# A change to a kernel

A Trainium2 kernel in Tile. Each change is traced through the code before it is run; then its result is given, and at the end why.

## The inputs

From the reference program:

~~~python
kernel_name = 'mk_macaron_d2_jaxref_r4_a1a2ec'
~~~

The reference program's inputs, by name, type and shape:

~~~text
L0_attn_x: float32 [8, 512, 256]
L0_attn_Wv: float32 [256, 256]
L0_attn_Wk: float32 [256, 256]
L0_attn_bk: float32 [256]
L0_attn_Wq: float32 [256, 256]
L0_attn_bq: float32 [256]
L0_attn_Wo: float32 [256, 256]
L0_ffn_w_gate: float32 [704, 256]
L0_ffn_w_up: float32 [704, 256]
L0_ffn_w_down: float32 [256, 704]
L1_attn_wq: float32 [256, 256]
L1_attn_aq: float32 [16, 256]
L1_attn_bq: float32 [256, 16]
L1_attn_wk: float32 [256, 256]
L1_attn_ak: float32 [16, 256]
L1_attn_bk: float32 [256, 16]
L1_attn_wv: float32 [256, 256]
L1_attn_av: float32 [16, 256]
L1_attn_bv: float32 [256, 16]
L1_attn_wo: float32 [256, 256]
L1_attn_ao: float32 [16, 256]
L1_attn_bo: float32 [256, 16]
L1_ffn_gamma_x: float32 [256]
L1_ffn_gamma_slot: float32 [256]
L1_ffn_slot_embeds: float32 [8, 128, 256]
L1_ffn_w1: float32 [256, 1024]
L1_ffn_w2: float32 [1024, 256]
~~~

## The kernel

This version passes the check below. Parts that the changes do not touch are left out, as marked.

~~~python
from contextlib import ExitStack
import numpy as np
import concourse.bacc as bacc
import concourse.bass as bass
import concourse.tile as tile
from concourse import mybir
from concourse._compat import with_exitstack
from concourse.bass_utils import run_bass_kernel_spmd
from concourse.masks import make_identity
FP = mybir.dt.float32
BF = mybir.dt.bfloat16
I32 = mybir.dt.int32
AF = mybir.ActivationFunctionType
ALU = mybir.AluOpType
AX = mybir.AxisListType
PSUM = bass.MemoryType.PSUM
P = 128
D = 256
KD = D // P
S = 512
NT = S // P
# ... lines 22 to 28 left out
SLOTS = 1024
NS = SLOTS // P
# ... lines 31 to 40 left out
NARROW = 6
XBUFS = 4
HIDS = 2
SLACK = 0.3
SHARE = {"front": 1.0, "back": 0.9, "experts": 1.15}
BEHIND = 60.0
# ... lines 47 to 53 stand in the diff
        self._nc = nc
        self.at = dict.fromkeys(("PE", "DVE", "ACT", "POOL", "SP"), 0.0)
        self._written, self._used = {}, {}
# ... lines 57 to 62 stand in the diff
        self.kept, self.fill = None, None
        self.tensor = _Engine(self, "PE", nc.tensor)
        self.vector = _Engine(self, "DVE", nc.vector)
        self.scalar = _Engine(self, "ACT", nc.scalar)
        self.gpsimd = _Engine(self, "POOL", nc.gpsimd)
        self.sync = _Engine(self, "SP", nc.sync)
    def used(self, t):
        return self._used.get(t.tensor.name, 0.0)
# ... lines 71 to 78 stand in the diff
        return [(x.tensor.name, k) for k in range(first // 512, last // 512 + 1)]
# ... lines 80 to 89 stand in the diff
    def emit(self, engine, op, call, args, kwargs):
        aps = [x for x in (*args, *kwargs.values()) if isinstance(x, bass.AP)]
        if engine == "DVE" and self.fill:
            while self.begins(engine, aps) > self.at[engine] + self.HOLE and self.fill():
                pass
        at, cost = self.begins(engine, aps), self.cost(engine, op, args, kwargs, aps)
        if self.shares(engine, op, aps):
            other = self.holds["POOL" if engine == "DVE" else "DVE"]
            for a, b in sorted(other):
                if a < at + cost and at < b:
                    at = b
            other[:] = [x for x in other if x[1] > at - 20.0]
            self.holds[engine].append((at, at + cost))
        cost *= self.slow(at, cost) if engine == "PE" else 1.0
        at += cost
# ... lines 105 to 112 stand in the diff
            for k in self._pieces(x):
                self._used[k] = (engine, at)
            self._used[x.tensor.name] = at
        call(*args, **kwargs)
    def shares(self, engine, op, aps):
        if engine == "DVE":
            ins = sum(x.tensor.name not in self.banks for x in aps[1:])
            return ins > 1 or (op == "tensor_scalar" and self.banks.isdisjoint(x.tensor.name for x in aps))
        return engine == "POOL" and len(aps) > 1
# ... lines 122 to 128 left out
        times = 1.0 if self.full else 2.0
        self.worked += cost * times
        return times
    def flush(self):
        kept, self.kept = self.kept, None
        for x in kept or ():
# ... lines 135 to 141 stand in the diff
                mode, took = None, 0.11
            else:
                out, lhs, rhs = aps[:3]
                n = int(np.prod(out.shape[1:])) / 1e3
                if rhs.dtype == BF:
                    mode, took = None, 0.02 + 0.42 * n
                else:
                    tiled = min(lhs.shape[0], lhs.shape[1]) <= 32
                    mode = lhs.shape if tiled else None
                    took = (1.67 * n + (0.2 if lhs.shape[0] <= 32 else 0.12)) / 4 if tiled else max(1.67 * n, 0.107)
# ... lines 152 to 159 left out
        if engine == "DVE":
            if op == "reciprocal":
                return 0.19 + 6.3 * n
            if op == "tensor_scalar" and "accum_out" not in kwargs and self.banks.isdisjoint(x.tensor.name for x in aps):
# ... lines 164 to 166 left out
class _Engine:
    def __init__(self, meter, name, engine):
        self._meter, self._name, self._engine = meter, name, engine
    def __getattr__(self, op):
        call = getattr(self._engine, op)
        def emit(*args, **kwargs):
# ... lines 173 to 176 left out
            if self._name != "PE" and m.kept is not None:
                m.kept.append((self._name, op, call, args, kwargs))
# ... lines 179 to 181 left out
class Lane:
    def __init__(self, name):
        self.name = name
        self.units = []
        self.gen = None
        self.banks, self.needs, self.token = "", (), False
        self.later = []
# ... lines 189 to 198 stand in the diff
    B = out.shape[0]
    const = ctx.enter_context(tc.tile_pool(name="const", bufs=1))
    xres = ctx.enter_context(tc.tile_pool(name="xres", bufs=1))
# ... lines 202 to 207 stand in the diff
    taken, kept = [], {}
    def take(kind, name, shape, keep=False):
        at, slot = free[kind].pop(0)
        t = psum.tile(shape, FP, tag=f"{kind}{slot}", name=name, bufs=1)
        nc.not_before(t, at)
        nc.banks.add(t.tensor.name)
        if keep:
            kept[name] = kind, slot, t
        else:
            taken.append((kind, slot, t))
        return t
    def pair(name):
        return take("p", name, [P, 2, 512])
    def one(name, keep=False):
        return take("o", name, [P, 512], keep)
    def drop(name):
        taken.append(kept.pop(name))
    def settle():
        for kind, slot, t in taken:
            free[kind].append((nc.used(t), slot))
            free[kind].sort()
        taken.clear()
    def wide(lane, name, *shape):
        return shaped(slab.tile([P, 1104], FP, tag=f"wide_{lane.name}", name=name, bufs=WIDE), shape)
    def narrow(lane, name, *shape):
        return shaped(slab.tile([P, 512], FP, tag=f"narrow_{lane.name}", name=name, bufs=NARROW), shape)
    def shaped(t, shape):
        n = int(np.prod(shape))
        if len(shape) == 1:
            return t[:, :n]
        if len(shape) == 2:
            return t[:, :n].rearrange("p (a b) -> p a b", b=shape[1])
        return t[:, :n].rearrange("p (a b c) -> p a b c", b=shape[1], c=shape[2])
    xs = {}
    def load_x(b):
        xs[b] = xres.tile([P, NT, D], FP, tag="x", name=f"x{b}", bufs=XBUFS)
        nc.sync.dma_start(out=xs[b], in_=a["L0_attn_x"][b].rearrange("(c p) d -> p c d", p=P))
    def store_x(b):
        nc.sync.dma_start(out=out[b].rearrange("(c p) d -> p c d", p=P), in_=xs.pop(b))
    def weight(name, shape, src, pool=const):
        t = pool.tile(shape, FP, tag=name, name=name)
        nc.sync.dma_start(out=t, in_=src)
        return t
    def rows(src):
        return src.rearrange("(c p) d -> p c d", p=P)
    ident = const.tile([P, P], FP, tag="ident", name="ident")
    make_identity(tc.nc, ident)
    identb = const.tile([P, P], BF, tag="identb", name="identb")
    nc.vector.tensor_copy(identb, ident)
    causalb = const.tile([P, 2, P], BF, tag="causalb", name="causalb")
    causalT = const.tile([P, P], FP, tag="causalT", name="causalT")
# ... lines 259 to 275 left out
    def normalise(lane, b, tiles, unit):
# ... lines 277 to 279 left out
        nm = f"{unit[:3]}_{b}_{len(numbers)}"
# ... lines 281 to 303 left out
        def norm():
            rstd = scale.pop()
            nsq = small.tile([P, NT], FP, tag="nsq", name=f"nsq_{nm}")[:, :n]
            nc.vector.tensor_tensor(nsq, rstd, rstd, ALU.mult)
            nc.vector.tensor_tensor(nsq, nsq, mv[:, :n, 1], ALU.mult)
            nc.vector.tensor_scalar(nsq, nsq, float(D), NORM_EPS**2, ALU.mult, ALU.max)
            rn = power(nsq, n, f"rn_{nm}")
            c = small.tile([P, NT], FP, tag="c", name=f"c_{nm}")[:, :n]
            nc.vector.scalar_tensor_tensor(c, rstd, float(D) ** 0.5, rn, ALU.mult, ALU.mult)
            scale.append(c)
        def rows_of_tile(k, t, y):
            nc.vector.tensor_scalar(
                y, xs[b][:, t, :], mv[:, k, 0:1], scale[0][:, k : k + 1], ALU.subtract, ALU.mult
            )
        steps = [(None, moments)] + [(None, norm)] * mixes
        for k, t in enumerate(tiles):
            ys[b].setdefault("tokens", []).append(("y", nm, t))
            steps.append((("y", nm, t), lambda k=k, t=t, y=ys[b][t]: rows_of_tile(k, t, y)))
        lane.later.append(Chain(steps))
# ... lines 323 to 326 left out
    def columns(lane, src, name):
        ps = pair(f"tr_{name}")
        for c in range(NT):
            for d in range(KD):
                nc.tensor.transpose(ps[:, d, c * P : (c + 1) * P], src[c][:, d * P : (d + 1) * P], ident)
        dst = wide(lane, f"yT_{name}", KD, S)
        nc.scalar.copy(dst, ps)
        return dst
    def quantise_steps(v, room, n, name, tiles):
        v3 = v.rearrange("p (n k) -> p n k", k=QBLK)
        big = room.bitcast(BF)
        t = {}
        def largest():
            t["scale"], t["rec"] = tiles(n, name)
            nc.vector.tensor_reduce(t["scale"], v3, AX.X, ALU.max, apply_absolute_value=True)
        def scales():
            nc.vector.tensor_scalar(t["scale"], t["scale"], -1.0 / 6.0, -1e-12, ALU.mult, ALU.min)
            nc.vector.reciprocal(t["rec"], t["scale"])
            nc.vector.tensor_scalar(t["rec"], t["rec"], -SHRINK, None, ALU.mult)
        def times(kind):
            nc.vector.tensor_tensor(v3, v3, t[kind].unsqueeze(2).to_broadcast([P, n, QBLK]), ALU.mult)
        def rounded(op):
            nc.vector.scalar_tensor_tensor(v, big, FLOOR, v, ALU.add, op)
        return [
            largest,
            scales,
            lambda: times("rec"),
            lambda: nc.scalar.activation(big, v, AF.Square, scale=STEEP),
            lambda: rounded(ALU.add),
            lambda: rounded(ALU.subtract),
            lambda: times("scale"),
        ]
# ... lines 359 to 364 stand in the diff
                small.tile([P, n], FP, tag=f"{kind}{n}_{lane.name}_{chain.place}", name=f"{kind}_{name}", bufs=1)
                for kind in ("scale", "rec")
            ]
        steps = quantise_steps(v, room, n, name, tiles)
        chain = Chain([(None, step) for step in steps[:-1]] + [(token, steps[-1])], needs, lane.places)
        lane.later.append(chain)
    def project(dst, yT, w, o):
        for d in range(KD):
            nc.tensor.matmul(dst, w[:, d, o * P : (o + 1) * P], yT[:, d, :], start=(d == 0), stop=(d == KD - 1))
    def project_tokens(dst, yT, w, tiles=range(NT)):
        for t in tiles:
            for d in range(KD):
                nc.tensor.matmul(
                    dst[:, t // 2, (t % 2) * D : (t % 2 + 1) * D],
# ... lines 379 to 385 left out
    w_in = const.tile([P, KD, 2 * FF], FP, tag="w_in", name="w_in")
    w_dn = const.tile([P, NFC, D], FP, tag="w_dn", name="w_dn")
    seT = const.tile([P, KD, SLOTS], FP, tag="seT", name="seT")
    w1g = const.tile([P, KD, HID], FP, tag="w1g", name="w1g")
    Wvo = const.tile([P, KD, D], FP, tag="Wvo", name="Wvo")
    dec = const.tile([P, S], FP, tag="dec", name="dec")
    half = const.tile([P, 2], FP, tag="half", name="half")
    mark = const.tile([P, 2], FP, tag="mark", name="mark")
    unmark = const.tile([P, 2], FP, tag="unmark", name="unmark")
    lora = {n: const.tile([P, KD, D], FP, tag=f"eff{n}", name=f"eff{n}") for n in "qkvo"}
    wt = {}
    def ffn_weights(prep):
        nw = 2 * FF // P
        full, rest = FF // P, FF % P
        gu = prep.tile([P, nw, D], FP, tag="gu", name="gu")
        wg, wu = a["L0_ffn_w_gate"], a["L0_ffn_w_up"]
        nc.sync.dma_start(out=gu[:, :full, :], in_=rows(wg[: full * P]))
        nc.sync.dma_start(out=gu[:rest, full, :], in_=wg[full * P :])
        nc.sync.dma_start(out=gu[rest:, full, :], in_=wu[: P - rest])
        nc.sync.dma_start(out=gu[:, full + 1 :, :], in_=rows(wu[P - rest :]))
        load_x(0)
        load_x(1)
        def room_of(n, name):
            return prep.tile([P, NT * D // 2], FP, tag="e", name=f"e_{name}", bufs=2)[:, : n // 2]
        def in_prep(n, name):
            return [prep.tile([P, n], FP, tag=f"{kind}{n}", name=f"{kind}_{name}") for kind in ("scale", "rec")]
# ... lines 412 to 422 left out
    def other_weights(lane, prep):
# ... lines 424 to 451 left out
        WvT = prep.tile([P, KD, D], FP, tag="WvT", name="WvT")
        ps = one("tr_wv")
        for d in range(KD):
            for c in range(KD):
                nc.tensor.transpose(
                    ps[:, d * D + c * P : d * D + (c + 1) * P], Wv[:, c, d * P : (d + 1) * P], ident
                )
        nc.scalar.copy(WvT, ps.rearrange("p (c d) -> p c d", c=KD))
        decls = prep.tile([P, NT - 1], FP, tag="decls", name="decls")
        for n in range(1, NT):
            nc.vector.tensor_scalar(decls[:, n - 1 : n], decl, DECAY ** ((n - 1) * P), None, ALU.mult)
# ... lines 463 to 467 left out
        ps = one("wvo")
        for c in range(KD):
            for d in range(KD):
                nc.tensor.matmul(
                    ps[:, c * D : (c + 1) * D],
                    WvT[:, d, c * P : (c + 1) * P],
# ... lines 474 to 478 left out
        for c0 in (0, 4):
            yield "p", (("w", "dnq", 0), ("w", "dnq", 1)), ("w", "dn", c0)
            ps = pair(f"dnt_{c0}")
            for c in range(c0, min(c0 + 4, NFC)):
                k = min(P, FF - c * P)
                for d in range(KD):
                    at = ps[:k, c // 2 % 2, (c % 2) * D + d * P : (c % 2) * D + (d + 1) * P]
                    nc.tensor.transpose(at, dn[:, d, c * P : c * P + k], ident)
            for c in range(c0, min(c0 + 4, NFC)):
                k = min(P, FF - c * P)
                nc.scalar.copy(w_dn[:k, c, :], ps[:k, c // 2 % 2, (c % 2) * D : (c % 2 + 1) * D])
        nc.vector.tensor_reduce(half, hmask.rearrange("p (r u) -> p u r", u=2), AX.X, ALU.add)
        id3 = ident.rearrange("p (r f) -> p f r", f=32)
        for u in range(2):
            nc.vector.tensor_reduce(mark[:, u : u + 1], id3[:, HD * (1 - u), :], AX.X, ALU.add)
        nc.vector.tensor_scalar(unmark, mark, -1.0, 1.0, ALU.mult, ALU.add)
        for n in "qkvo":
            wT, la, lb = parts[n]
            yield "o", (), None
            ps = one(f"lora_{n}")
            for d in range(KD):
                nc.tensor.matmul(ps[:, d * D : (d + 1) * D], la[:, d * P : (d + 1) * P], lb, start=True, stop=True)
            nc.vector.scalar_tensor_tensor(
                lora[n], ps.rearrange("p (c d) -> p c d", c=KD), 1.0 / RANK, wT, ALU.mult, ALU.add
            )
        yield "", (), None
        gxs = prep.tile([P, KD], FP, tag="gxs", name="gxs")
        nc.vector.tensor_tensor(gxs, gx, gs, ALU.mult)
# ... lines 507 to 513 stand in the diff
        rn = power(ss, NS, "rn_se")
        nc.vector.tensor_scalar(ss, rn, float(D) ** 0.5, None, ALU.mult)
        yield "", (), None
        for c in range(NS):
            nc.scalar.activation(se[:, c, :], se[:, c, :], AF.Copy, scale=ss[:, c : c + 1])
        for h in range(NS // NT):
            for d in range(KD):
                yield "o", (), None
                ps = one(f"se_{h}_{d}")
                for c in range(NT):
                    nc.tensor.transpose(
                        ps[:, c * P : (c + 1) * P], se[:, h * NT + c, d * P : (d + 1) * P], ident
                    )
                nc.scalar.activation(seT[:, d, h * S : (h + 1) * S], ps, AF.Copy, scale=gxs[:, d : d + 1])
    def ffn(lane, b, tag, after):
        nm = f"f{tag}_{b}"
        y = ys.pop(b)
        yTs, hs, hTs = {}, {}, {}
        def rows_quantised(t):
            needs = [k for k in y["tokens"] if k[2] == t]
            quantise_later(lane, y[t], y["room", t][:, : D // 2], D // QBLK, f"x_{nm}_{t}", ("x", nm, t), needs)
        def rows_turned(t):
            ps = one(f"tr_{nm}_{t}")
            for d in range(KD):
                nc.tensor.transpose(ps[:, d * P : (d + 1) * P], y[t][:, d * P : (d + 1) * P], ident)
            yTs[t] = y["room", t].rearrange("p (d t) -> p d t", d=KD)
            nc.scalar.copy(yTs[t], ps[:, : KD * P].rearrange("p (d t) -> p d t", d=KD))
        def gate_up(t, f):
            if f == 0:
                hs[t] = wide(lane, f"h_{nm}_{t}", 3, FH)
            h = hs[t][:, f, :]
            ps = pair(f"gu_{nm}_{t}_{f}")
# ... lines 546 to 555 left out
            nc.vector.tensor_tensor(h, h, ps[:, 1, :FH], ALU.mult)
            if f:
                flat = hs[t].rearrange("p u n -> p (u n)")
                quantise_later(lane, flat[:, :FF], flat[:, FF:], FF // QBLK, f"h_{nm}_{t}", ("h", nm, t))
        def hidden_turned(t):
            h = hs.pop(t).rearrange("p u n -> p (u n)")
            ps = pair(f"hTp_{nm}_{t}")
            for f in range(NFC):
                nc.tensor.transpose(ps[:, f // 4, (f % 4) * P : (f % 4 + 1) * P], h[:, f * P : (f + 1) * P], ident)
            hTs[t] = hT = wide(lane, f"hT_{nm}_{t}", NFC, P)
# ... lines 566 to 591 left out
    def retention(lane, b, after):
        nm = f"r_{b}"
# ... lines 594 to 597 left out
        for n in "kq":
            yield "p", (("yT", nm),), (n, nm)
            ps = pair(f"{n}_{nm}")
            kq[n] = wide(lane, f"{n}T_{nm}", KD, S)
            for o in range(KD):
                project(ps[:, o, :], yT, wt[n], o)
            for o in range(KD):
                nc.scalar.activation(kq[n][:, o, :], ps[:, o, :], AF.Sigmoid, bias=wt[f"b{n}"][:, o : o + 1])
        yield "p", (("yT", nm), ("w", "vo")), ("v", nm)
        ps = pair(f"v_{nm}")
        project_tokens(ps, yT, Wvo)
        v = wide(lane, f"v_{nm}", NT, D)
        nc.scalar.copy(v, tokens(ps))
        aT = {}
        for g in range(2):
            yield "p", (("k", nm), ("q", nm), ("w", "dec")), ("a", nm, g)
            ps = pair(f"a_{nm}_{g}")
            room = None
            for c in range(2):
                j = 2 * g + c
                w = S - j * P
# ... lines 619 to 626 left out
            for c in range(2):
                j = 2 * g + c
                w = S - j * P
                if j == 2:
                    room = narrow(lane, f"aT_{nm}_{g}", S)
                aT[j] = room[:, c * 2 * P : c * 2 * P + w] if g else narrow(lane, f"aT_{nm}_{g}_{c}", w)
                nc.vector.tensor_tensor(aT[j], ps[:, c, :w], dec[:, :w], ALU.mult)
        for g in range(NT // 2):
            yield "o", (("v", nm), ("a", nm, 0), ("a", nm, 1)), None
            ps = one(f"y_{nm}_{g}")
# ... lines 637 to 641 left out
                        v[:, j, :],
                        start=(j == 0),
                        stop=(j == i),
                    )
            xv = xs[b][:, 2 * g : 2 * g + 2, :]
            nc.vector.tensor_tensor(xv, xv, ps.rearrange("p (c d) -> p c d", c=2), ALU.add)
# ... lines 648 to 656 stand in the diff
        nm = f"m{tag}_{b}"
        begun.append((b, tag))
        y = ys.pop(b)
# ... lines 660 to 668 stand in the diff
                ps = pair(f"lt_{nm}_{g}")
                for c in range(2):
                    project(ps[:, c, :], yT, seT, 2 * g + c)
                for c in range(2):
                    j = 2 * g + c
# ... lines 674 to 761 stand in the diff
        nm = f"e{tag}_{b}"
        slTs, lg = held.pop((b, tag))
        proc = ep.tile([P, NS, W], FP, tag="proc", name=f"proc_{nm}")
        nc.gpsimd.memset(proc[:, :, D:], 2.0)
# ... lines 766 to 779 stand in the diff
                hid = ep.tile([P, 4, QS], FP, tag="hid", name=f"hid_{nm}_{q}_{m}", bufs=HIDS)
                nc.scalar.activation(hid, ps.rearrange("p u (c n) -> p (u c) n", c=2), AF.Gelu)
                hids.append(hid)
            if q == NQ - 1:
                drained.add((b, tag))
            yield "o", (("h", nm, q, 0), ("h", nm, q, 1)), ("p", nm, q)
            ps = one(f"p_{nm}_{q}")
            for n in range(NH):
                for c in range(2):
                    nc.tensor.matmul(
                        ps[:, c * D : (c + 1) * D],
                        hids[n // 4][:, n % 4, c * P : (c + 1) * P],
                        wt["2"][:, n, :],
                        start=(n == 0 and c == 0),
                        stop=(n == NH - 1 and c == 1),
# ... lines 795 to 801 stand in the diff
                    po[:, :W], lg[:, j, i * P : (i + 1) * P], proc[:, j, :], start=(j == 0), stop=(j == NS - 1)
                )
            rs = small.tile([P, 1], FP, tag="rsc", name=f"rs_{nm}_{i}")
            nc.vector.reciprocal(rs, po[:, D:W])
            xv = xs[b][:, i, :]
            nc.vector.scalar_tensor_tensor(xv, po[:, :D], rs, xv, ALU.mult, ALU.add)
        mixed.add((b, tag))
        if tag == 2:
            store_x(b)
    NG = HPT // 2
    VW = HD + 1
    def attention(lane, b, after):
        nm = f"a_{b}"
        y = ys.pop(b)
        va = wide(lane, f"va_{nm}", NT * HEADS * VW + 16)
        nc.gpsimd.memset(va, 1.0)
        yield "p", tuple(y["tokens"]), ("yT", nm)
        yT = columns(lane, y, nm)
        qv, kv = {}, {}
        def qk(o):
            ps = pair(f"qk_{nm}_{o}")
            project(ps[:, 0, :], yT, lora["q"], o)
            project(ps[:, 1, :], yT, lora["k"], o)
            for u in range(2):
                q_ = narrow(lane, f"qv_{nm}_{o}_{u}", S)
                k_ = narrow(lane, f"kv_{nm}_{o}_{u}", S)
                nc.scalar.activation(k_, ps[:, 1, :], AF.Identity, scale=unmark[:, u : u + 1], bias=mark[:, u : u + 1])
                nc.vector.tensor_scalar(q_, ps[:, 0, :], half[:, u : u + 1], None, ALU.mult)
# ... lines 830 to 833 left out
        ps = pair(f"v_{nm}")
        project_tokens(ps, yT, lora["v"])
        for u in range(2):
            for c in range(2):
                nc.scalar.copy(
# ... lines 839 to 843 left out
        cx = wide(lane, f"cx_{nm}", NT, D)
        def rows_of(r):
            return slice(32 * r, 32 * (r + 1))
        by_query = (((0, 0), (2, P)), ((3, 0),), ((1, 0),))
        by_key = (((0, 0),), ((1, 0), (3, S - P)), ((2, 0),))
        NK = len(by_key)
        def four(name, lhs, rhs, parts, mask, between=lambda: None):
            ps = [pair(f"{name}_{g}") for g in range(2)]
# ... lines 852 to 860 left out
            first, n = parts[0][3], len(parts)
            for r in range(NG):
                if n == 1:
                    at, m = bank[r][:, first : first + P], mask[:, 0, :]
                else:
                    step = (parts[1][3] - first) // P
# ... lines 867 to 873 left out
        def largest(n, k):
# ... lines 875 to 880 left out
            for g in range(2):
                for i, c in by_query[k]:
                    cols = nmx[u][:, i, :].rearrange("p (r f) -> p r f", f=32)
                    nc.vector.tensor_reduce(
# ... lines 885 to 888 left out
                        negate=True,
# ... lines 890 to 895 left out
        def weights(n, k, between=lambda: None):
            parts, end = [], 0
            for j, c in by_key[k]:
                end = c + S - j * P
                parts.append((slice(j * P, (j + 1) * P), slice(j * P, S), slice(c, end), c))
            return four(f"st_{nm}_{n}_{k}", kv[n], qv[n], parts, None, between), end
# ... lines 902 to 921 left out
        def tokens_again(n, ctxT):
# ... lines 923 to 927 left out
            rs = small.tile([P, NT, NG], FP, tag="rs16", name=f"rs_{nm}_{n}")
# ... lines 929 to 943 left out
        for n in range(N):
# ... lines 945 to 947 left out
            for k in range(NK):
                if k == 0:
                    yield "ppo", (("q", nm, n), ("v", nm)), ("st", nm, n, k)
                    ps, end = weights(n, k)
                    pc = one(f"c_{nm}_{n}", keep=True)
                else:
                    yield "pp", (("q", nm, n), ("st", nm, n, k - 1)), ("st", nm, n, k)
                    ps, end = weights(n, k, lambda: values(n, k - 1, pc, pT))
                pT = exponentials(n, k, ps, end)
# ... lines 957 to 962 left out
            yield "", (("st", nm, n, NK - 1), ("v", nm)), ("ctx", nm, n)
            values(n, NK - 1, pc, pT)
            ctxT = narrow(lane, f"ctx_{nm}_{n}", S)
            nc.scalar.copy(ctxT, pc)
            drop(f"c_{nm}_{n}")
            if n + 1 < N:
                yield "o", tuple(("s", nm, n + 1, k) for k in range(NK)), ("q", nm, n + 1)
                lower(n + 1)
        yield "o", (("ctx", nm, N - 1),), ("cx", nm, N - 1)
        tokens_again(N - 1, ctxT)
        yield "p", tuple(("cx", nm, n) for n in range(N)), ("cxT", nm)
        cxT = columns(lane, [cx[:, t, :] for t in range(NT)], f"cx_{nm}")
        for g in range(NT // 2):
            yield "o", (("cxT", nm),), None
            ps = one(f"o_{nm}_{g}")
# ... lines 978 to 987 left out
            nc.vector.tensor_tensor(xv, xv, ps.rearrange("p (c d) -> p c d", c=2), ALU.add)
            normalise(lane, b, (2 * g, 2 * g + 1), after)
    done = {}
    def go(lane, chain):
        if chain.places is not None and chain.place is None:
            chain.place = chain.places.pop(0)
        token, step = chain.steps.pop(0)
        step()
        chain.ready = nc.end + (nc.HOP if nc.last != "DVE" else 0.0)
        if token:
            done[token] = nc.end
        if not chain.steps:
# ... lines 1000 to 1014 stand in the diff
            nc.fill = None
            go(*found)
            nc.fill = fill
        return bool(found)
    def advance(lane):
        while True:
            if lane.gen is None:
                if not lane.units or not lane.units[0][0]():
                    return False
                lane.gen = lane.units.pop(0)[1](lane)
            if lane.token is not False:
                return True
            nxt = next(lane.gen, None)
            if nxt is None:
                lane.gen = None
                continue
            lane.banks, lane.needs, token = nxt
            if lane.banks is None:
                return False
            lane.token = token
            return True
    def begins(lane):
        at = 0.0
# ... lines 1038 to 1043 left out
        for t in lane.needs:
            if t not in done:
                return None
            at = max(at, done[t])
        return at + nc.HOP
    def emit(lane):
        busy = nc.at["PE"]
        token, lane.token = lane.token, False
        late, lane.later, nc.kept = lane.later, [], []
        nxt = next(lane.gen, None)
        late, lane.later = lane.later, late
# ... lines 1055 to 1057 left out
        lane.later += late
        if token:
            done[token] = nc.end
        lane.spent += (nc.at["PE"] - busy) / SHARE[lane.name]
        settle()
        if nxt is None:
            lane.gen = None
        else:
            lane.banks, lane.needs, lane.token = nxt
            if lane.banks is None:
                lane.token = False
    def drive(until=lambda: False):
        while not until():
            live = [lane for lane in lanes if advance(lane)]
            if not live and not any(lane.later for lane in lanes):
                break
            least = min((lane.spent for lane in live), default=0.0)
# ... lines 1075 to 1080 stand in the diff
                    go(*found)
                    continue
            when = {lane.name: begins(lane) for lane in live}
            able = [lane for lane in live if when[lane.name] is not None]
            ready = [lane for lane in able if when[lane.name] <= now + SLACK]
            if ready:
# ... lines 1087 to 1094 stand in the diff
                assert able, [(lane.name, lane.banks, lane.needs) for lane in live]
                emit(min(able, key=lambda lane: when[lane.name]))
    def always():
        return True
    def loading(b):
        def unit(lane):
# ... lines 1101 to 1103 left out
    def front(b):
        return [
# ... lines 1106 to 1109 left out
            (room_to_mix, lambda lane: dispatch(lane, b, 1, ep)),
        ]
    def back(b):
        return [
            (lambda: (b, 1) in mixed, lambda lane: enter(lane, b, "attention")),
            (always, lambda lane: attention(lane, b, "dispatch")),
            (room_to_mix, lambda lane: dispatch(lane, b, 2, ep)),
        ]
    def room_to_mix():
        return len(begun) < len(mixed) + 2
    lanes = [Lane(name) for name in SHARE]
    for lane, b in zip(lanes, range(2)):
        lane.units = front(b)
    lanes[1].spent = BEHIND
    with tc.tile_pool(name="prep", bufs=1) as prep:
        ffn_weights(prep)
        lanes[2].units = [(always, lambda lane: other_weights(lane, prep))]
        drive(lambda: not lanes[2].units and lanes[2].gen is None and not lanes[2].later)
    ep = ctx.enter_context(tc.tile_pool(name="experts", bufs=1))
    for b in range(B):
        if b + 2 < B:
            lanes[0].units.append((lambda b=b: b < 2 or (b - 2, 2) in mixed, loading(b + 2)))
            lanes[0].units += front(b + 2)
        lanes[0 if b == B - 2 else 1].units += back(b)
    lanes[2].units = [
        (lambda n=n: n < len(begun) and begun[n] in slotted, lambda lane, n=n: experts(lane, *begun[n], ep))
# ... lines 1136 to 1139 left out
def _constants():
    t = np.arange(P, dtype=np.float64)
    ahead = t[None, :] - t[:, None]
    own = np.arange(P)[:, None] // HD == np.arange(HPT)[None, :]
    return {
        "decay_T": np.where(ahead >= 0, DECAY ** np.maximum(ahead, 0), 0.0),
# ... lines 1146 to 1166 left out
~~~

## The check

Each version is built for the chip and then run in the instruction-level simulator with its race detector on. The run must end, and the outputs must be finite and agree with the reference within bounds. A version can fail by a data race, a semaphore race, a deadlock, NaN or inf, wrong values, a read of memory that it has not written, or a refusal by the build. The simulator fills memory that was never written with NaN and refuses most reads of bytes that still belong to an earlier tile. Tile gives a tile its slot at its first write; tiles of one tag take their slots in the order in which the code first writes them, while other ready work may be reordered; a deadlock over slots is found when the kernel is built.

## Change 1, to the kernel above

~~~diff
--- before.py
+++ after.py
@@ -47,7 +47,8 @@
 class Meter:
     LOADS = {AF.Exp: "exp", AF.Gelu: "gelu", AF.Silu: "silu", AF.Sigmoid: "sigmoid"}
     HOP = 0.12
-    BYTES, LANDS = 270e3, 1.8
+    BYTES, LANDS = 220e3, 1.4
+    RUN = 0.0036
     STRETCH = 3.413
     HOLE = 0.3
     def __init__(self, nc):
@@ -57,6 +58,7 @@
         self._table, self._mode = None, None
         self.end, self.last = 0.0, None
         self.moved = 0.0
+        self.far = set()
         self.stretch, self.worked, self.full = self.STRETCH, 0.0, False
         self.banks = set()
         self.holds = {"DVE": [], "POOL": []}
@@ -71,8 +73,9 @@
     def not_before(self, t, at):
         for k in self._pieces(t):
             self._used[k] = (None, at)
-    @staticmethod
-    def _pieces(x):
+    def _pieces(self, x):
+        if x.tensor.name in self.far:
+            return [(x.tensor.name, 0)]
         pitch, free = x.ap[0][0], x.ap[1:]
         first = x.offset % pitch if pitch else x.offset
         last = first + sum(s * (n - 1) for s, n in free)
@@ -80,10 +83,12 @@
     def begins(self, engine, aps):
         at = self.at[engine]
         for x in aps:
+            if x is aps[0] and x.tensor.name in self.far:
+                continue
             for k in self._pieces(x):
                 who, t = self._written.get(k, (engine, 0.0))
                 at = max(at, t if who == engine else t + self.HOP)
-        for k in self._pieces(aps[0]):
+        for k in self._pieces(aps[0]) if aps[0].tensor.name not in self.far else ():
             who, t = self._used.get(k, (engine, 0.0))
             at = max(at, t if who == engine else t + self.HOP)
         return at
@@ -105,8 +110,10 @@
         self.at[engine] = self.end = at
         self.last = engine
         if engine == "SP":
-            self.moved = max(self.moved, at) + int(np.prod(aps[0].shape)) * 4 / self.BYTES
-            at = self.moved + self.LANDS
+            runs = int(np.prod(aps[1].shape[:-1])) if aps[1].ap[-1][0] == 1 else int(np.prod(aps[1].shape))
+            bytes_ = int(np.prod(aps[0].shape)) * 4
+            self.moved = max(self.moved, at) + max(bytes_ / self.BYTES, runs * self.RUN)
+            self.end = at = self.moved + self.LANDS
         for k in self._pieces(aps[0]):
             self._written[k] = (engine, at)
         for x in aps:
@@ -135,7 +142,7 @@
             self.emit(*x)
     def cost(self, engine, op, args, kwargs, aps):
         if engine == "SP":
-            return 0.35
+            return 0.45
         n = max(int(np.prod(x.shape[1:])) for x in aps[:2]) / 1e3
         if engine == "PE":
             if op == "transpose":
@@ -189,10 +196,11 @@
         self.spent = 0.0
         self.places = [0, 1]
 class Chain:
-    def __init__(self, steps, needs=(), places=None):
+    def __init__(self, steps, needs=(), places=None, first=False):
         self.steps, self.needs, self.places = list(steps), needs, places
         self.place = None
         self.ready = 0.0
+        self.first = first
 @with_exitstack
 def macaron(ctx: ExitStack, tc: tile.TileContext, a: dict, out: bass.AP):
     nc = Meter(tc.nc)
@@ -202,6 +210,7 @@
     small = ctx.enter_context(tc.tile_pool(name="small", bufs=6))
     psum = ctx.enter_context(tc.tile_pool(name="psum", bufs=1, space=PSUM))
     slab = ctx.enter_context(tc.tile_pool(name="slab", bufs=1))
+    dram = ctx.enter_context(tc.tile_pool(name="dram", bufs=1, space=bass.MemoryType.DRAM))
     ctx.enter_context(tc.manual_schedule())
     W = D + 1
     free = {"p": [(0.0, k) for k in range(3)], "o": [(0.0, k) for k in range(2)]}
@@ -359,6 +368,42 @@
     def run(steps):
         for step in steps:
             step()
+    BLK = 32
+    NB = P // BLK
+    def sent(step):
+        step.sent = True
+        return step
+    def through_hbm(turn, dst, n, name):
+        t = {}
+        def away():
+            turn()
+            t["d"] = d = dram.tile([P, NB, n], FP, tag=f"d{n}", name=f"d_{name}", bufs=6)
+            nc.far.add(d.tensor.name)
+            z = dst().rearrange("p (b n) -> p b n", b=NB)
+            to = d.rearrange("(b i) a n -> i b a n", b=NB)
+            for k in range(NB):
+                nc.sync.dma_start(out=to[:, :, k, :], in_=z[BLK * k : BLK * (k + 1)])
+        def back():
+            nc.sync.dma_start(out=dst(), in_=t["d"].rearrange("p a n -> p (a n)"))
+        return [away, sent(back)]
+    def blocks(dst, src):
+        nc.vector.transpose(dst, src)
+    few = const.tile([P, BLK], FP, tag="few", name="few")
+    nc.gpsimd.memset(few, 0.0)
+    def spread_later(lane, fill_few, n, rows, needs, token, name):
+        t = {}
+        def away():
+            z = small.tile([P, BLK], FP, tag="z", name=f"z_{name}", bufs=2)
+            fill_few()
+            nc.vector.transpose(z, few)
+            t["d"] = d = dram.tile([n, P], FP, tag=f"row{n}", name=f"row_{name}", bufs=6)
+            nc.far.add(d.tensor.name)
+            for k in range(NB):
+                nc.sync.dma_start(out=d[:, BLK * k : BLK * (k + 1)], in_=z[BLK * k : BLK * k + n, :])
+        def back():
+            row = t["d"].rearrange("(o n) p -> o (n p)", o=1)
+            nc.sync.dma_start(out=rows(), in_=row.to_broadcast([P, n * P]))
+        lane.later.append(Chain([(None, away), (token, sent(back))], needs, first=True))
     def quantise_later(lane, v, room, n, name, token, needs=()):
         def tiles(n, name):
             return [
@@ -507,7 +552,7 @@
         for d in range(KD):
             nc.scalar.activation(w1g[:, d, :], w1g[:, d, :], AF.Copy, scale=gx[:, d : d + 1])
         ss = prep.tile([P, NS], FP, tag="ss", name="ss")
-        sq = prep.tile([P, D], FP, tag="sq", name="sq")
+        sq = prep.tile([P, KD, D], FP, tag="WvT", name="sq")[:, 0, :]
         for c in range(NS):
             nc.scalar.activation(sq, se[:, c, :], AF.Square, accum_out=ss[:, c : c + 1])
         nc.vector.tensor_scalar(ss, ss, NORM_EPS**2, None, ALU.max)
@@ -648,9 +693,6 @@
             normalise(lane, b, (2 * g, 2 * g + 1), after)
     NQ = 4
     QS = SLOTS // NQ
-    def spread(ps, cols, n):
-        for c in range(n):
-            nc.tensor.transpose(ps[:, c * P : (c + 1) * P], cols[:, c : c + 1].to_broadcast([P, P]), ident)
     begun, slotted, drained, mixed = [], set(), set(), set()
     held = {}
     def dispatch(lane, b, tag, ep):
@@ -660,9 +702,47 @@
         yield "p", tuple(y["tokens"]), ("yT", nm)
         yT = columns(lane, y, nm)
         lg = ep.tile([P, NS, S], FP, tag="lg", name=f"lg_{nm}", bufs=2)
-        smax = small.tile([P, NS], FP, tag="smax", name=f"smax_{nm}")
-        most = small.tile([P, 2, NT], FP, tag="most", name=f"most_{nm}")
-        sm, eds = {}, {}
+        smax = small.tile([P, NS], FP, tag="smax", name=f"smax_{nm}", bufs=2)
+        sums = small.tile([P, NS], FP, tag="sums", name=f"sums_{nm}", bufs=2)
+        most = small.tile([P, NT], FP, tag="most", name=f"most_{nm}", bufs=2)
+        eds, later, rb = {}, {}, {}
+        def weights(h):
+            def one_tile(j):
+                jj = j % NT
+                if jj == 0:
+                    for g in range(2):
+                        eds[h, g] = wide(lane, f"ed_{nm}_{h}_{g}", 2 * S)
+                e = narrow(lane, f"e_{nm}_{j}", S)
+                nc.scalar.activation(
+                    e, lg[:, j, :], AF.Exp, bias=smax[:, j : j + 1], accum_out=sums[:, j : j + 1]
+                )
+                later[j] = e
+            def turn(j):
+                e = later.pop(j)
+                for g in range(2):
+                    v = eds[h, g].rearrange("p (b i n j) -> p n i b j", b=NB, i=2, n=NT)
+                    blocks(v[:, j % NT], e[:, g * 2 * P : (g + 1) * 2 * P].rearrange("p (i b t) -> p i b t", i=2, b=NB))
+            steps = []
+            for j in range(h * NT, (h + 1) * NT):
+                steps += [(None, lambda j=j: one_tile(j)), (None, lambda j=j: turn(j))]
+            ways = [through_hbm(lambda: None, lambda g=g: eds[h, g], 2 * NT * BLK, f"ed_{nm}_{h}_{g}") for g in range(2)]
+            last = steps.pop()[1]
+            def all_away():
+                last()
+                for w in ways:
+                    w[0]()
+            steps.append((("away", nm, h), all_away))
+            needs = (("lt", nm, 2 * h), ("lt", nm, 2 * h + 1))
+            lane.later.append(Chain(steps, needs, first=True))
+            for g in range(2):
+                lane.later.append(Chain([(("ed", nm, h, g), ways[g][1])], (("away", nm, h),)))
+            def room():
+                if h not in rb:
+                    rb[h] = narrow(lane, f"rb_{nm}_{h}", S)
+                return rb[h]
+            def over():
+                nc.vector.reciprocal(few[:, :NT], sums[:, h * NT : (h + 1) * NT])
+            spread_later(lane, over, NT, room, (("away", nm, h),), ("rb", nm, h), f"rb_{nm}_{h}")
         for h in range(2):
             for g in (2 * h, 2 * h + 1):
                 yield "p", (("yT", nm),), ("lt", nm, g)
@@ -674,88 +754,69 @@
                     nc.vector.tensor_scalar(
                         lg[:, j, :], ps[:, c, :], 1.0, None, ALU.mult, ALU.max, accum_out=smax[:, j : j + 1]
                     )
-        def maxima(h):
-            ps = one(f"sm_{nm}_{h}")
-            spread(ps, smax[:, h * NT : (h + 1) * NT], NT)
-            sm[h] = narrow(lane, f"sm_{nm}_{h}", S)
-            nc.scalar.copy(sm[h], ps)
-        def turned(h, g):
-            ps = pair(f"l_{nm}_{h}_{g}")
-            for c in range(2):
-                i = 2 * g + c
-                for jj in range(NT):
-                    nc.tensor.transpose(
-                        ps[:, c, jj * P : (jj + 1) * P], lg[:, h * NT + jj, i * P : (i + 1) * P], ident
-                    )
-            t = wide(lane, f"ed_{nm}_{h}_{g}", 2, S)
-            nc.vector.tensor_tensor(t, ps, sm[h].unsqueeze(1).to_broadcast([P, 2, S]), ALU.subtract)
-            two = slice(2 * g, 2 * g + 2)
-            nc.vector.tensor_reduce(most[:, h, two], ps, AX.X, ALU.max, negate=True)
-            nc.scalar.activation(t, t, AF.Exp)
-            if h:
-                nc.vector.tensor_tensor(most[:, 0, two], most[:, 0, two], most[:, 1, two], ALU.min)
-            eds[h, g] = t
-        for h in range(2):
-            yield "o", (("lt", nm, 2 * h), ("lt", nm, 2 * h + 1)), ("sm", nm, h)
-            maxima(h)
-        for h in range(2):
-            for g in range(2):
-                yield "p", (("sm", nm, h),), ("ed", nm, h, g)
-                turned(h, g)
-        yield "o", (("ed", nm, 0, 0), ("ed", nm, 0, 1), ("ed", nm, 1, 0), ("ed", nm, 1, 1)), ("nm", nm)
+                two = smax[:, 2 * g : 2 * g + 2]
+                nc.vector.tensor_scalar(two, two, -1.0, None, ALU.mult)
+                if g % 2:
+                    weights(h)
+        top = []
+        def highest(j):
+            if j == 1:
+                top.append(narrow(lane, f"top_{nm}", S))
+            nc.vector.tensor_tensor(top[0], lg[:, 0, :] if j == 1 else top[0], lg[:, j, :], ALU.max)
+        lane.later.append(
+            Chain(
+                [(("top", nm) if j == NS - 1 else None, lambda j=j: highest(j)) for j in range(1, NS)],
+                (("lt", nm, 1), ("lt", nm, 3)),
+            )
+        )
+        yield "o", (("top", nm),), ("most", nm)
         ps = one(f"nm_{nm}")
-        spread(ps, most[:, 0, :], NT)
-        tm = narrow(lane, f"tm_{nm}", S)
-        nc.scalar.copy(tm, ps)
+        for i in range(NT):
+            nc.tensor.transpose(ps[:, i * P : (i + 1) * P], top[0][:, i * P : (i + 1) * P], ident)
+        nc.vector.tensor_reduce(
+            most, ps.rearrange("p (i n) -> p i n", i=NT), AX.X, ALU.max, negate=True
+        )
+        tms = []
+        def room_tm():
+            if not tms:
+                tms.append(narrow(lane, f"tm_{nm}", S))
+            return tms[0]
+        def mosts():
+            nc.vector.tensor_copy(few[:, :NT], most)
+        spread_later(lane, mosts, NT, room_tm, (("most", nm),), ("nm", nm), f"nm_{nm}")
         def less(j):
             hs = lg[:, j : j + 2, :]
-            nc.vector.tensor_tensor(hs, hs, tm.unsqueeze(1).to_broadcast([P, 2, S]), ALU.add)
+            nc.vector.tensor_tensor(hs, hs, tms[0].unsqueeze(1).to_broadcast([P, 2, S]), ALU.add)
         def combine(j):
             hs = lg[:, j : j + 2, :]
             nc.scalar.activation(hs, hs, AF.Exp)
         lane.later.append(
             Chain(
                 [(None, lambda j=j: less(j)) for j in range(0, NS, 2)]
-                + [(("cw", nm) if j == NS - 2 else None, lambda j=j: combine(j)) for j in range(0, NS, 2)]
+                + [(("cw", nm) if j == NS - 2 else None, lambda j=j: combine(j)) for j in range(0, NS, 2)],
+                (("nm", nm), ("away", nm, 0), ("away", nm, 1)),
             )
         )
-        slTs, sls = [], {}
-        def slots(q):
-            ps = pair(f"sl_{nm}_{q}")
-            for c in range(2):
-                j = 2 * q + c
-                for i in range(NT):
-                    nc.tensor.matmul(
-                        ps[:, c, :W],
-                        eds[j // NT, i // 2][:, i % 2, (j % NT) * P : (j % NT + 1) * P],
-                        y["all"][:, i, :],
-                        start=(i == 0),
-                        stop=(i == NT - 1),
-                    )
-            rs = small.tile([P, 2, 1], FP, tag="rs", name=f"rst_{nm}_{q}")
-            nc.vector.reciprocal(rs, ps[:, :, D:W])
-            sls[q] = narrow(lane, f"sl_{nm}_{q}", 2, D)
-            for c in range(2):
-                nc.vector.tensor_scalar(sls[q][:, c, :], ps[:, c, :D], rs[:, c, :], None, ALU.mult)
-        def slots_turned(q):
-            ps = one(f"slT_{nm}_{q}")
-            for d in range(KD):
-                for c in range(2):
-                    nc.tensor.transpose(
-                        ps[:, d * QS + c * P : d * QS + (c + 1) * P], sls[q][:, c, d * P : (d + 1) * P], ident
-                    )
-            slT = ep.tile([P, KD, QS], FP, tag="slT", name=f"slT_{nm}_{q}", bufs=4)
-            nc.scalar.copy(slT, ps.rearrange("p (d n) -> p d n", d=KD))
-            slTs.append(slT)
+        slTs = {}
+        def slots(h, d):
+            ps = one(f"sl_{nm}_{h}_{d}")
+            for i in range(NT):
+                nc.tensor.matmul(
+                    ps,
+                    y["all"][:, i, d * P : (d + 1) * P],
+                    eds[h, i // 2].rearrange("p (a i n j) -> p i n a j", a=NB, i=2, n=NT)[:, i % 2],
+                    start=(i == 0),
+                    stop=(i == NT - 1),
+                )
+            if d == 0:
+                slTs[h] = ep.tile([P, KD, S], FP, tag="slT", name=f"slT_{nm}_{h}", bufs=2)
+            nc.vector.tensor_tensor(slTs[h][:, d, :], ps, rb[h], ALU.mult)
         while begun.index((b, tag)) and begun[begun.index((b, tag)) - 1] not in drained:
             yield None, (), None
-        for q in range(NQ + 1):
-            if q < NQ:
-                yield "p", (("nm", nm),) if q < NQ - 1 else (("cw", nm),), ("sl", nm, q)
-                slots(q)
-            if q:
-                yield "o", (("sl", nm, q - 1),), ("slT", b, tag, q - 1)
-                slots_turned(q - 1)
+        for h in range(2):
+            for d in range(KD):
+                yield "o", (("ed", nm, h, 0), ("ed", nm, h, 1), ("rb", nm, h)), ("slT", b, tag, h, d)
+                slots(h, d)
         held[b, tag] = slTs, lg
         slotted.add((b, tag))
     def experts(lane, b, tag, ep):
@@ -766,14 +827,14 @@
         for q in range(NQ):
             hids = []
             for m in range(NH // 4):
-                yield "p", (("slT", b, tag, q),), ("h", nm, q, m)
+                yield "p", tuple(("slT", b, tag, q // 2, d) for d in range(KD)), ("h", nm, q, m)
                 ps = pair(f"h_{nm}_{q}_{m}")
                 for c in range(4):
                     for d in range(KD):
                         nc.tensor.matmul(
                             ps[:, c // 2, (c % 2) * QS : (c % 2 + 1) * QS],
                             w1g[:, d, (4 * m + c) * P : (4 * m + c + 1) * P],
-                            slTs[q][:, d, :],
+                            slTs[q // 2][:, d, (q % 2) * QS : (q % 2 + 1) * QS],
                             start=(d == 0),
                             stop=(d == KD - 1),
                         )
@@ -795,7 +856,7 @@
                     )
             nc.scalar.copy(proc[:, 2 * q : 2 * q + 2, :D], ps.rearrange("p (c d) -> p c d", c=2))
         for i in range(NT):
-            yield "o", tuple(("p", nm, q) for q in range(NQ)), None
+            yield "o", tuple(("p", nm, q) for q in range(NQ)) + (("cw", f"m{tag}_{b}"),), None
             po = one(f"mo_{nm}_{i}")
             for j in range(NS):
                 nc.tensor.matmul(
@@ -1000,15 +1061,30 @@
             lane.later.remove(chain)
             if chain.places is not None:
                 chain.places.append(chain.place)
+    def is_sent(chain):
+        return getattr(chain.steps[0][1], "sent", False)
+    def since(chain):
+        if any(t not in done for t in chain.needs):
+            return None
+        return max([chain.ready] + [done[t] for t in chain.needs])
     def put_off(by):
         found = []
         for lane in lanes:
-            for chain in lane.later:
+            for chain in sorted(lane.later, key=lambda c: not c.first):
                 free_place = chain.places is None or chain.place is not None or chain.places
-                if chain.ready <= by and free_place and all(t in done for t in chain.needs):
+                at = since(chain)
+                if not is_sent(chain) and at is not None and at <= by and free_place:
                     found.append((lane, chain))
                     break
-        return min(found, key=lambda x: x[0].spent, default=None)
+        return min(found, key=lambda x: (not x[1].first, x[0].spent), default=None)
+    def to_send():
+        found = [
+            (since(chain), n, lane, chain)
+            for n, lane in enumerate(lanes)
+            for chain in lane.later
+            if is_sent(chain) and since(chain) is not None
+        ]
+        return min(found, key=lambda x: x[:2], default=(float("inf"), 0, None, None))
     def fill():
         found = put_off(nc.at["DVE"])
         if found:
@@ -1075,6 +1151,10 @@
             for lane in lanes:
                 lane.spent = max(lane.spent, least - 30.0) if lane in live else max(lane.spent, least)
             now = nc.at["PE"]
+            at, _, lane, chain = to_send()
+            if at <= now:
+                go(lane, chain)
+                continue
             if nc.at["DVE"] <= now + 0.5:
                 found = put_off(max(now, nc.at["DVE"]))
                 if found:
@@ -1087,8 +1167,14 @@
                 emit(min(ready, key=lambda lane: lane.spent))
                 continue
             first = min((when[lane.name] for lane in able), default=float("inf"))
-            found = put_off(max(nc.at["DVE"], min(first, min(
-                (c.ready for lane in lanes for c in lane.later), default=first))))
+            soonest = min(
+                (since(c) for lane in lanes for c in lane.later if not is_sent(c) and since(c) is not None),
+                default=float("inf"),
+            )
+            if at <= min(first, max(nc.at["DVE"], soonest)) and at < float("inf"):
+                go(lane, chain)
+                continue
+            found = put_off(max(nc.at["DVE"], min(first, soonest)))
             if found and not (able and first <= nc.at["DVE"]):
                 go(*found)
             else:
~~~

### Trace

1. The hunks, in order.
   - Meter constants, `far`, `_pieces`, `begins`, `emit`, `cost`: the Python timing model only.
   - `Chain` gains `first`.
   - A DRAM pool `dram` opens.
   - New helpers are `through_hbm`, `blocks`, `spread_later`, the const tile `few` [128,32], tag `z` (2 bufs), and DRAM tags `d256` and `row4` (6 each).
   - `sq` moves onto tag `WvT`.
   - `spread` goes.
   - `dispatch` is rewritten: `sums`, `eds` by VectorE transposes and DRAM, `rb`, `top`, `most`, `tm`, and `slT` as 2 tiles of [128,2,512].
   - `experts` indexes `slTs[q // 2]` and waits on `cw`.
   - `put_off`, `to_send` and `drive` choose when to emit a DMA step.

2. Timing model: can it change data or crash? `begins` skips only the first operand when it is far, and `_pieces` is now a method that every printed caller reaches through `self`. `dma_start` passes `out` then `in_`, so `aps[1]` is the source. The model alters emission order and the tags that tiles take. Tile still derives the waits.

3. `sq = prep.tile([P, KD, D], FP, tag="WvT", name="sq")[:, 0, :]`. Does it overwrite live data? The last printed reader of WvT is the `wvo` matmul, earlier in the same generator. The slot passes over after that reader, and 256 columns are written. Nothing is lost.

4. Block transpose layout. `e` holds slots of tile j on partitions and 512 tokens free. For g, the input is [128,2,4,32] and the output is `v[:, j % NT]`, also [128,2,4,32], with steps 128, 256, 1. The Trainium skill says VectorE transposes 32x32 blocks independently. So partition 32s+t, at (b,i,n,c), receives the weight of slot 32s+c of tile n for token i·128+32b+t. With n=0..3 and i=0,1, all 4·2·4·32 = 1024 columns are written before the DMA reads them.

5. The DRAM trip. `to = d.rearrange("(b i) a n -> i b a n", b=NB)` gives [32,4,4,256]. For k=0, `to[:, :, 0, :]` is [32,4,256] and the source `z[0:32]` is [32,4,256]. For k=3 the source is partitions 96..127. Afterwards `d[32b+t, s, (i n c)]` holds token 32b+t and slot block s. The four writes cover [128,4,256] exactly, and both sides keep partitions in dim 0. `back` reads [128,1024] contiguously.
   In `slots`, "p (a i n j) -> p i n a j" with i%2 gives [128,4,4,32], ordered n·128+a·32+j, which is the slot number. That is 512 outputs, one PSUM bank.

6. Is `back` ordered after the four `away` DMAs? The skill says a shared queue does not order DMAs, so a completion wait is needed. `d` is a pool tile and `eds` is a slab tile. Tile tracks RAW on `d` and WAR on `eds`, and `back` is emitted after `away` by the `("away", nm, h)` token. The ordering does not rest on the queue.

7. `spread_later`. `few` is fully memset, then columns 0..3 are rewritten. `nc.vector.transpose(z, few)` puts few[32k+t, i] at z[32k+i, t]. The DMA takes `z[32k:32k+4, :]` into `d[:, 32k:32k+32]`, so row i holds value (i, partition). The broadcast row is i·128+p, matching step 5's slot order for `rb` and token order for `tm`. Fill and transpose sit in one step, so two lanes cannot interleave on `few`. Tile orders the WAR between uses.

8. Values. `smax` is the token maximum per slot, negated pair by pair before `weights(h)`. `exp(lg+smax)` with `accum_out=sums[:, j:j+1]` sums over 512 tokens. `ps` is sum of y·E as [feature, slot], and multiplying by `rb` normalises per column. The old code divided by column D of `ps`, the product with column D of `y["all"]`. The lines that fill that column are left out, but the ones-column reading fits `proc`'s own use of `W`.
   For the combine, `highest` runs j=1..7 over 8 tiles. Four transposes put tokens on partitions, and a negated max gives `most`. `less` adds it to `lg`, as before.

9. Does `less` overwrite `lg` too early? Its chain needs `nm` (after `top` has read `lg`) and both `away` tokens (after every Exp read). `experts` waits for `("cw", f"m{tag}_{b}")`, the same name dispatch uses. This closes.

10. Narrow slots, 6 per lane. `one_tile` and `turn` alternate, so one `e` is live. Add `rb` 0 and 1, `top` and `tm`: at most 5 together in dispatch. Leftover attention or retention tiles have their readers already emitted.
    Wide: `yT` and eds[0] overlap while `lt` 2 and 3 project, which makes three. eds[1] comes after `lt` 3, when yT's readers are emitted, so at most four eds plus released tiles. The old code also held four eds. No growth appears in the count needed at once.

11. DRAM tiles: how many `d256` tiles can be outstanding? One dispatch makes 4, and `room_to_mix` allows two dispatches, 8 in all. Each has its last read in its `back`. `to_send` emits it as soon as modelled time reaches the `away` completion, a few µs later, while a second dispatch needs its whole `lt` phase.

12. `slT`, 2 bufs: h=0,1 per dispatch. The next dispatch yields None until the previous is in `drained`, which is set after the last `h` matmul emission. q=0..3 read `slTs[0]`, `slTs[0]`, `slTs[1]`, `slTs[1]` at column 0 or 256, and both d tokens are awaited. `smax`, `sums` and `most` with 2 bufs match the two dispatches in flight.

13. Termination of `drive`: with only sent chains left, first and soonest are inf, so `at <= inf` and `at < inf` sends the chain. Chains without sent steps still go through `put_off`.

14. Operands: fp32 in SBUF for the VectorE transposes; `tensor_tensor(slT, ps, rb)` has one PSUM input; DMA touches only SBUF and DRAM, and issues from SP. The moving operand has three free dims against a flat output, equal in count. Whether the builder accepts the shape mismatch, or the 4-D transpose, is not printed. The new SBUF tiles `few`, `z` and `sums` take a few hundred bytes, while `sq` frees 1 KiB.

15. Forecast: no fault is established. The riskiest new access is `back`, writing `eds` from DRAM that four DMAs filled. It is closed by the tracked tile `d` and by `lane.later.append(Chain([(("ed", nm, h, g), ways[g][1])], (("away", nm, h),)))`. What remains is builder limits on the new operand shapes, and slot pressure. A pass is the likelier result.

Verdict before the run: it passes the check (chance of passing: 70 in 100).

### Result

The version passed the check. It also gave the right result on a Trainium2 chip.

## Why change 1 passed

A near version deadlocked:

~~~text
DeadlockException: Deadlock detected!
Tile top_m1_0_1678 (needed by I-1679, InstTensorTensor from kernel.py::123) is waiting for a slot of tag 'wide_front' of pool 'slab' (bufs=5); all of that tag's slots are held by ed_m1_0_0_0_1532, ed_m1_0_0_1_1533, ed_m1_0_1_0_1584, ed_m1_0_1_1_1585, y_dis_0_15_1290.
If the tiles on a line above must be live at the same time, raise bufs= for their tag or give some of them another tag.
  line 1251, in kernel: with tile.TileContext(nc) as tc:
~~~

From that version to this one:

~~~diff
--- before.py
+++ after.py
@@ -761,12 +761,10 @@
         top = []
         def highest(j):
-            if j == 2:
-                top.append(wide(lane, f"top_{nm}", 2, S))
-            nc.vector.tensor_tensor(top[0], top[0] if j > 2 else lg[:, :2, :], lg[:, j : j + 2, :], ALU.max)
-        def of_two():
-            nc.vector.tensor_tensor(top[0][:, 0, :], top[0][:, 0, :], top[0][:, 1, :], ALU.max)
+            if j == 1:
+                top.append(narrow(lane, f"top_{nm}", S))
+            nc.vector.tensor_tensor(top[0], lg[:, 0, :] if j == 1 else top[0], lg[:, j, :], ALU.max)
         lane.later.append(
             Chain(
-                [(None, lambda j=j: highest(j)) for j in range(2, NS, 2)] + [(("top", nm), of_two)],
+                [(("top", nm) if j == NS - 1 else None, lambda j=j: highest(j)) for j in range(1, NS)],
                 (("lt", nm, 1), ("lt", nm, 3)),
             )
@@ -775,5 +773,5 @@
         ps = one(f"nm_{nm}")
         for i in range(NT):
-            nc.tensor.transpose(ps[:, i * P : (i + 1) * P], top[0][:, 0, i * P : (i + 1) * P], ident)
+            nc.tensor.transpose(ps[:, i * P : (i + 1) * P], top[0][:, i * P : (i + 1) * P], ident)
         nc.vector.tensor_reduce(
             most, ps.rearrange("p (i n) -> p i n", i=NT), AX.X, ALU.max, negate=True
~~~

The wide slots were the easiest place to break. In dispatch the four `eds` tiles and the tile behind `y["all"]` stay live until the `slots` matmuls read them. The message counts exactly these: `bufs=5`, held by `ed_m1_0_0_0_1532`, `ed_m1_0_0_1_1533`, `ed_m1_0_1_0_1584`, `ed_m1_0_1_1_1585` and `y_dis_0_15_1290`. Nothing is left for a sixth.

The near version took one: `top.append(wide(lane, f"top_{nm}", 2, S))`. Its first write, I-1679, waits for a release. The release needs the `slots` matmuls, which the generator emits only after the unit that yields on `("top", nm)` and transposes `top[0]`. The message names the waiting tile and the holders; that those transposes close the cycle is likely, read from the code.

Here `top.append(narrow(lane, f"top_{nm}", S))` with `for j in range(1, NS)` folds the eight `lg` tiles into one [128,512] tile under another tag. `NARROW = 6` covers even one `e` from the chain of each half, two `rb`, `top` and `tm` of a dispatch. Wide demand stays at five, as in the old `dispatch`, which also made four `eds` and read `y["all"]` in `slots`. The rule, that tiles of a tag that must be live at the same time may not exceed its bufs, is in the message.

The trace in hindsight. The forecast was right. Step 10 decided it: it places `top` among the narrow tiles and finds no growth in wide demand. Its wide count is short, however. Step 10, "which makes three", is false: yT, two `eds` and the tile behind `y["all"]` are four. Step 10, "at most four eds plus released tiles", is false: `y["all"]` is still unread by `slots`, so the count is five, all of `bufs=5`. Step 10, "so one `e` is live", does not follow from the code: `one_tile` and `turn` alternate within one chain, but `put_off` may run the chain of the other half in between, so two can be live. The trace thus missed that the tag had no slot to spare. It compared with the old code without `WIDE`, whose value is left out. Step 8 rested on left-out lines for column D. The pass settles step 14's doubts over the matmul shapes and the 4-D transpose.

To carry over. When a change adds a tile to a rotating tag, count every tile of that tag whose last read is emitted after the new tile's first write, including inputs made by an earlier unit such as `y["all"]`, and compare with bufs.
